# FP8 token transposes before the FFN, priority and ordering of the convolution matmuls, and a tighter phase schedule

A Trainium2 kernel in Tile, reviewed for correctness before it was run.

## The reference

~~~python
import numpy as np
import jax
import jax.numpy as jnp
def _softmax(x, axis=-1):
    return jax.nn.softmax(x, axis=axis)
def _gelu(x):
    return jax.nn.gelu(x, approximate=True)
def _silu(x):
    return jax.nn.silu(x)
def _sigmoid(x):
    return jax.nn.sigmoid(x)
def _layernorm(x, axis=-1, eps=1e-5):
    m = jnp.mean(x, axis=axis, keepdims=True)
    v = jnp.var(x, axis=axis, keepdims=True)
    return (x - m) / jnp.sqrt(v + eps)
def _scatter_add(tgt, idx, src, axis=0):
    return tgt.at[idx].add(src)
def _segment_sum(src, seg, n):
    return jax.ops.segment_sum(src, seg, n)
kernel_name = 'mk_conv_attn_hybrid_d2_conv_nhwc96_61e016'
def setup_inputs(seed: int = 0):
    np.random.seed(seed)
    _w = jnp.asarray
    def _rec_inputs():
        import jax
        import jax.numpy as jnp
        _gk = jax.random.key(seed)
        x = 7.572e-06 + 1 * jax.random.normal(jax.random.fold_in(_gk, 1), (32, 56, 56, 96), jnp.float32)
        return x
    x = _rec_inputs()
    def _L0_conv_setup():
        import jax, jax.numpy as jnp
        import numpy as np
        D_MODEL = 96
        RATIO = 2
        D_INNER = D_MODEL * RATIO
        D_CONV = 3
        LN_EPS = 1e-05
        key = jax.random.key(seed)
        k = jax.random.split(key, 6)
        B, H, W = (32, 56, 56)
        x = jax.random.normal(k[0], (B, H, W, D_MODEL), dtype=jnp.float32)
        ln_w = jnp.ones((D_MODEL,), jnp.float32)
        ln_b = jnp.zeros((D_MODEL,), jnp.float32)
        w_in = jax.random.normal(k[1], (D_MODEL, 2 * D_INNER), jnp.float32) * (1.0 / np.sqrt(D_MODEL))
        b_in = jnp.zeros((2 * D_INNER,), jnp.float32)
        conv_w = jax.random.normal(k[2], (D_CONV, D_CONV, D_INNER, D_MODEL), jnp.float32) * (1.0 / np.sqrt(D_CONV * D_CONV * D_INNER))
        conv_b = jnp.zeros((D_MODEL,), jnp.float32)
        return {'x': x, 'ln_w': ln_w, 'ln_b': ln_b, 'w_in': w_in, 'b_in': b_in, 'conv_w': conv_w, 'conv_b': conv_b}
    _L0_conv_all = _L0_conv_setup()
    _L0_conv_in = {k: v for k, v in _L0_conv_all.items() if k in ('ln_w', 'ln_b', 'w_in', 'b_in', 'conv_w', 'conv_b', )}
    del _L0_conv_all
    def _L1_attn_setup():
        import jax, jax.numpy as jnp
        import numpy as np
        B, N, C, H = (32, 4096, 96, 192)
        EPS = 1e-05
        def _bn(v, gamma, beta, mean, var):
            return (v - mean) * (gamma / jnp.sqrt(var + EPS)) + beta
        key = jax.random.key(seed)
        ks = jax.random.split(key, 8)
        s = 0.05
        return {'x': jax.random.normal(ks[0], (B, N, C), dtype=jnp.float32), 'w1': jax.random.normal(ks[1], (H, C), dtype=jnp.float32) * s, 'bn1_gamma': jnp.ones((H,), jnp.float32), 'bn1_beta': jnp.zeros((H,), jnp.float32), 'bn1_mean': jnp.zeros((H,), jnp.float32), 'bn1_var': jnp.ones((H,), jnp.float32), 'r': jax.random.normal(ks[2], (H, H), dtype=jnp.float32) * s, 'i': jax.random.normal(ks[3], (H, H), dtype=jnp.float32) * s, 'rb': jax.random.normal(ks[4], (H,), dtype=jnp.float32) * s, 'ib': jax.random.normal(ks[5], (H,), dtype=jnp.float32) * s, 'w2': jax.random.normal(ks[6], (C, H), dtype=jnp.float32) * s, 'bn2_gamma': jnp.ones((C,), jnp.float32), 'bn2_beta': jnp.zeros((C,), jnp.float32), 'bn2_mean': jnp.zeros((C,), jnp.float32), 'bn2_var': jnp.ones((C,), jnp.float32)}
    _L1_attn_all = _L1_attn_setup()
    _L1_attn_in = {k: v for k, v in _L1_attn_all.items() if k in ('w1', 'bn1_gamma', 'bn1_beta', 'bn1_mean', 'bn1_var', 'r', 'i', 'rb', 'ib', 'w2', 'bn2_gamma', 'bn2_beta', 'bn2_mean', 'bn2_var', )}
    del _L1_attn_all
    def _L1_ffn_setup():
        import jax, jax.numpy as jnp
        import numpy as np
        def _float_quantize(x, exp_bits, man_bits):
            bias = 2 ** (exp_bits - 1) - 1
            _, e = jnp.frexp(x)
            e = e - 1
            e = jnp.maximum(e, 1 - bias)
            scale = jnp.exp2((e - man_bits).astype(x.dtype))
            q = jnp.round(x / scale) * scale
            max_val = jnp.asarray((2.0 - 2.0 ** (-man_bits)) * 2.0 ** bias, x.dtype)
            q = jnp.where(jnp.abs(q) > max_val, jnp.sign(q) * jnp.inf, q)
            return jnp.where(x == 0, jnp.zeros_like(x), q)
        EXP_MUL, MAN_MUL = (5, 2)
        EXP_ACC, MAN_ACC = (5, 10)
        q_mul = lambda x: _float_quantize(x, EXP_MUL, MAN_MUL)
        q_acc = lambda x: _float_quantize(x, EXP_ACC, MAN_ACC)
        def _qlinear(x, W, b):
            y = q_acc(jnp.einsum('bsk,nk->bsn', q_mul(x), q_mul(W)))
            return q_acc(y + q_mul(b))
        key = jax.random.key(seed)
        ks = jax.random.split(key, 5)
        n_embd, hidden = (96, 4 * 96)
        B, S = (16, 4096)
        s_in = 1.0 / np.sqrt(n_embd)
        s_h = 1.0 / np.sqrt(hidden)
        return {'x': jax.random.normal(ks[0], (B, S, n_embd), jnp.float32), 'W1': jax.random.normal(ks[1], (hidden, n_embd), jnp.float32) * s_in, 'b1': jax.random.normal(ks[2], (hidden,), jnp.float32) * s_in, 'W2': jax.random.normal(ks[3], (n_embd, hidden), jnp.float32) * s_h, 'b2': jax.random.normal(ks[4], (n_embd,), jnp.float32) * s_h}
    _L1_ffn_all = _L1_ffn_setup()
    _L1_ffn_in = {k: v for k, v in _L1_ffn_all.items() if k in ('W1', 'b1', 'W2', 'b2', )}
    del _L1_ffn_all
    return {
        "x": x,
        "L0_conv_ln_w": _L0_conv_in["ln_w"],
        "L0_conv_ln_b": _L0_conv_in["ln_b"],
        "L0_conv_w_in": _L0_conv_in["w_in"],
        "L0_conv_b_in": _L0_conv_in["b_in"],
        "L0_conv_conv_w": _L0_conv_in["conv_w"],
        "L0_conv_conv_b": _L0_conv_in["conv_b"],
        "L1_attn_w1": _L1_attn_in["w1"],
        "L1_attn_bn1_gamma": _L1_attn_in["bn1_gamma"],
        "L1_attn_bn1_beta": _L1_attn_in["bn1_beta"],
        "L1_attn_bn1_mean": _L1_attn_in["bn1_mean"],
        "L1_attn_bn1_var": _L1_attn_in["bn1_var"],
        "L1_attn_r": _L1_attn_in["r"],
        "L1_attn_i": _L1_attn_in["i"],
        "L1_attn_rb": _L1_attn_in["rb"],
        "L1_attn_ib": _L1_attn_in["ib"],
        "L1_attn_w2": _L1_attn_in["w2"],
        "L1_attn_bn2_gamma": _L1_attn_in["bn2_gamma"],
        "L1_attn_bn2_beta": _L1_attn_in["bn2_beta"],
        "L1_attn_bn2_mean": _L1_attn_in["bn2_mean"],
        "L1_attn_bn2_var": _L1_attn_in["bn2_var"],
        "L1_ffn_W1": _L1_ffn_in["W1"],
        "L1_ffn_b1": _L1_ffn_in["b1"],
        "L1_ffn_W2": _L1_ffn_in["W2"],
        "L1_ffn_b2": _L1_ffn_in["b2"],
    }
def reference(x, L0_conv_ln_w, L0_conv_ln_b, L0_conv_w_in, L0_conv_b_in, L0_conv_conv_w, L0_conv_conv_b, L1_attn_w1, L1_attn_bn1_gamma, L1_attn_bn1_beta, L1_attn_bn1_mean, L1_attn_bn1_var, L1_attn_r, L1_attn_i, L1_attn_rb, L1_attn_ib, L1_attn_w2, L1_attn_bn2_gamma, L1_attn_bn2_beta, L1_attn_bn2_mean, L1_attn_bn2_var, L1_ffn_W1, L1_ffn_b1, L1_ffn_W2, L1_ffn_b2):
    import jax
    import jax.numpy as jnp
    def _L0_conv_ref(x, ln_w, ln_b, w_in, b_in, conv_w, conv_b):
        import jax, jax.numpy as jnp
        import numpy as np
        D_MODEL = 96
        RATIO = 2
        D_INNER = D_MODEL * RATIO
        D_CONV = 3
        LN_EPS = 1e-05
        mu = jnp.mean(x, axis=-1, keepdims=True)
        var = jnp.mean(jnp.square(x - mu), axis=-1, keepdims=True)
        h = (x - mu) * jax.lax.rsqrt(var + LN_EPS) * ln_w + ln_b
        xz = jnp.einsum('bhwc,cd->bhwd', h, w_in) + b_in
        x1, z = jnp.split(xz, 2, axis=-1)
        y = jax.lax.conv_general_dilated(x1, conv_w, window_strides=(1, 1), padding='SAME', dimension_numbers=('NHWC', 'HWIO', 'NHWC')) + conv_b
        return x + jax.nn.silu(y)
    def _L1_attn_ref(x, w1, bn1_gamma, bn1_beta, bn1_mean, bn1_var, r, i, rb, ib, w2, bn2_gamma, bn2_beta, bn2_mean, bn2_var):
        import jax, jax.numpy as jnp
        import numpy as np
        B, N, C, H = (32, 4096, 96, 192)
        EPS = 1e-05
        def _bn(v, gamma, beta, mean, var):
            return (v - mean) * (gamma / jnp.sqrt(var + EPS)) + beta
        h = jnp.einsum('bnc,hc->bnh', x, w1)
        h = jax.nn.relu(_bn(h, bn1_gamma, bn1_beta, bn1_mean, bn1_var))
        X = jnp.fft.fft(h, axis=1, norm='ortho')
        rd = jnp.diagonal(r)
        idg = jnp.diagonal(i)
        xr = jax.nn.relu(X.real * rd - X.imag * idg + rb)
        xi = jax.nn.relu(X.imag * rd + X.real * idg + ib)
        y = jnp.fft.ifft(xr + 1j * xi, axis=1, norm='ortho').real.astype(jnp.float32)
        o = jnp.einsum('bnh,ch->bnc', y, w2)
        return _bn(o, bn2_gamma, bn2_beta, bn2_mean, bn2_var)
    def _L1_ffn_ref(x, W1, b1, W2, b2):
        import jax, jax.numpy as jnp
        import numpy as np
        def _float_quantize(x, exp_bits, man_bits):
            bias = 2 ** (exp_bits - 1) - 1
            _, e = jnp.frexp(x)
            e = e - 1
            e = jnp.maximum(e, 1 - bias)
            scale = jnp.exp2((e - man_bits).astype(x.dtype))
            q = jnp.round(x / scale) * scale
            max_val = jnp.asarray((2.0 - 2.0 ** (-man_bits)) * 2.0 ** bias, x.dtype)
            q = jnp.where(jnp.abs(q) > max_val, jnp.sign(q) * jnp.inf, q)
            return jnp.where(x == 0, jnp.zeros_like(x), q)
        EXP_MUL, MAN_MUL = (5, 2)
        EXP_ACC, MAN_ACC = (5, 10)
        q_mul = lambda x: _float_quantize(x, EXP_MUL, MAN_MUL)
        q_acc = lambda x: _float_quantize(x, EXP_ACC, MAN_ACC)
        def _qlinear(x, W, b):
            y = q_acc(jnp.einsum('bsk,nk->bsn', q_mul(x), q_mul(W)))
            return q_acc(y + q_mul(b))
        h = jax.nn.relu(_qlinear(x, W1, b1))
        y = _qlinear(h, W2, b2)
        return y
    def _gn(v, G=32, eps=1e-5):
        B_, H_, W_, C_ = v.shape
        g = v.reshape(B_, H_, W_, G, C_ // G)
        m = jnp.mean(g, axis=(1, 2, 4), keepdims=True)
        s = jnp.var(g, axis=(1, 2, 4), keepdims=True)
        return ((g - m) / jnp.sqrt(s + eps)).reshape(v.shape)
    def _ln_c(v, eps=1e-6):
        m = jnp.mean(v, axis=-1, keepdims=True)
        s = jnp.var(v, axis=-1, keepdims=True)
        return (v - m) / jnp.sqrt(s + eps)
    def _ln_t(v, eps=1e-5):
        m = jnp.mean(v, axis=-1, keepdims=True)
        s = jnp.var(v, axis=-1, keepdims=True)
        return (v - m) / jnp.sqrt(s + eps)
    def _to_tokens(v):
        B_, H_, W_, C_ = v.shape
        return v.reshape(B_, H_ * W_, C_)
    def _from_tokens(t, like):
        return t.reshape(like.shape)
    x = _L0_conv_ref(x, L0_conv_ln_w, L0_conv_ln_b, L0_conv_w_in, L0_conv_b_in, L0_conv_conv_w, L0_conv_conv_b)
    t = _to_tokens(x)
    t = t + _L1_attn_ref(_ln_t(t), L1_attn_w1, L1_attn_bn1_gamma, L1_attn_bn1_beta, L1_attn_bn1_mean, L1_attn_bn1_var, L1_attn_r, L1_attn_i, L1_attn_rb, L1_attn_ib, L1_attn_w2, L1_attn_bn2_gamma, L1_attn_bn2_beta, L1_attn_bn2_mean, L1_attn_bn2_var)
    t = t + _L1_ffn_ref(_ln_t(t), L1_ffn_W1, L1_ffn_b1, L1_ffn_W2, L1_ffn_b2)
    x = _from_tokens(t, x)
    return x
~~~

## The kernel before

This version passed the check below.

~~~python
from contextlib import ExitStack
import numpy as np
import concourse.bass as bass
import concourse.tile as tile
from concourse import mybir
from concourse.masks import make_identity
from concourse._compat import with_exitstack
F32 = mybir.dt.float32
F16 = mybir.dt.float16
F8 = mybir.dt.float8e5
AF = mybir.ActivationFunctionType
ALU = mybir.AluOpType
AX = mybir.AxisListType
C = 96
HW = 56
N = HW * HW
N1, N2 = 112, 28
S = 56
NP = S // 2
PG = 4
NS = NP // PG
UNITS = ((0, 8), (8, 16), (16, 24), (24, 28))
H = 192
FF = 384
WG, WC = HW // 4, 6
PAIRS = ((1, 3), (2, 4), (0, 5))
G4 = 4
NG = N2 // G4
EPS = 1e-5
LN_CHUNKS = ((0, 8), (8, 16), (16, 24), (24, 28))
NT, CT = 4, N2 // 4
CB, NR = 32, 3
HALVES = ((0, 4), (4, NG))
ORDER = [CT * t + g for g in range(NG) for t in range(NT)]
LN_W, LN_B, B_IN, BN1, BN2, NPAR = 0, 1, 2, 4, 12, 16
RD, IDG, RB, IB = range(4)
def width(p):
    return 2 * N2 + (p < UNITS[0][1])
def first(p):
    return 2 * (2 * N2 * p + min(p, UNITS[0][1]))
@with_exitstack
def hybrid_kernel(ctx: ExitStack, tc: tile.TileContext, x, par, spar, cpar, w_in, conv_w, w1, w2, fw1, fb1, fw2, fb2, fa, fb, ib, ia, rows6, out):
    nc = tc.nc
    nb = x.shape[0]
    const = ctx.enter_context(tc.tile_pool(name="const", bufs=1))
    ident = const.tile([128, 128], F32, name="ident")
    make_identity(nc, ident)
    mhalf = const.tile([N1, N2], F32, name="mhalf")
    nc.gpsimd.memset(mhalf, -0.5)
    fa_sb = const.tile([N1, 112], F32, name="fa_sb")
    ia_sb = const.tile([113, N1], F32, name="ia_sb")
    fb_sb = const.tile([112, first(NP)], F32, name="fb_sb")
    ib_sb = const.tile([114, NP, 112], F32, name="ib_sb")
    par_sb = const.tile([C, NPAR], F32, name="par_sb")
    spar_sb = const.tile([128, 2, 4], F32, name="spar_sb")
    cpar_sb = const.tile([128, NR], F32, name="cpar_sb")
    wv = const.tile([C + 1, WC, 3, C], F32, name="wv")
    rows6_sb = const.tile([N1, 2 * WC * WG], F32, name="rows6_sb")
    w1a = const.tile([C + 1, H], F32, name="w1a")
    w2x = const.tile([128, C], F32, name="w2x")
    w2y = const.tile([128, 2, C], F32, name="w2y")
    w1q = const.tile([C, FF], F8, name="w1q")
    w2q = const.tile([128, 3, C], F8, name="w2q")
    b1q = const.tile([128, 3], F32, name="b1q")
    b2q = const.tile([N1, G4, C], F16, name="b2q")
    xas = [const.tile([N1, 8, C + 1], F32, name=f"xa{i}") for i in range(2)]
    img = const.tile([C + 1, 2, N2 + 2, WC, WG], F32, name="img")
    ys = [const.tile([113, G4, C], F32, name=f"y{i}") for i in range(4)]
    scal = const.tile([128, 3, 2], F32, name="scal")
    xnp = ctx.enter_context(tc.tile_pool(name="xnp", bufs=2))
    sums = ctx.enter_context(tc.tile_pool(name="sums", bufs=8))
    stp = ctx.enter_context(tc.tile_pool(name="stp", bufs=3))
    psum = ctx.enter_context(tc.tile_pool(name="psum", bufs=1, space=bass.MemoryType.PSUM))
    psq = ctx.enter_context(tc.tile_pool(name="psq", bufs=2, space=bass.MemoryType.PSUM))
    def stats(t, kind, b, i):
        n = t.shape[1]
        name = f"{kind}_{b}_{i}"
        st = stp.tile([N1, n, 3], F32, tag=f"st{kind}", name=f"st_{name}")
        for j in range(0, n, 2):
            nc.vector.bn_stats(
                st[:, j : j + 2].rearrange("p j s -> p (j s)"), t[:, j : j + 2, :C].rearrange("p j c -> p c j")
            )
        var = stp.tile([N1, n], F32, tag="var", name=f"var_{name}")
        nc.vector.tensor_scalar(var, st[:, :, 2], 1.0 / C, EPS, ALU.mult, ALU.add)
        rs = sums.tile([N1, n], F32, tag=f"rs{kind}", name=f"rs_{name}")
        nc.gpsimd.tensor_tensor(rs, var, mhalf[:, :n], ALU.pow)
        return st[:, :, 1], var, rs
    def to_channels(xs, b, g, kind):
        rows = xs.shape[2]
        ps = psum.tile([rows, G4, N1], F32, tag="tp", name=f"tp_{kind}_{b}_{g}")
        for j in range(G4):
            nc.tensor.transpose(ps[:, j, :], xs[:, j, :], ident[:N1, :N1])
        return ps
    def image(xa, b, g, t0):
        ps = psq.tile([C + 1, 2, 2, WC * WG], F32, tag="q", name=f"im_{b}_{g}_{t0}")
        for j in range(2):
            nc.tensor.matmul(ps[:, j], xa[:, j, :], rows6_sb, start=True, stop=True)
        j0 = CT * t0 + g + 1
        nc.scalar.copy(img[:, :, j0 : j0 + CT + 1 : CT].rearrange("c h j k g -> c j h (k g)"), ps)
    def conv(s, b, r, part):
        ps = s[part] = psq.tile([128, 2, 2, CT, WG], F32, tag="q", name=f"cv_{b}_{r}_{part}")
        for at, k in enumerate(PAIRS[part]):
            for dx in range(3):
                for t in range(NT):
                    cols = img[:, :, CT * t + dx : CT * (t + 1) + dx, k, :]
                    w = wv[:, k, dx, r * CB : (r + 1) * CB]
                    nc.tensor.matmul(ps[t * CB : (t + 1) * CB, at], w, cols, start=(dx == 0), stop=(dx == 2))
        if part == 0:
            m = s["m"] = work.tile([128, 2, 2, CT, WG], F32, tag="m", name=f"m_{b}_{r}")
            nc.scalar.copy(m, s.pop(0))
    def conv_sums(s, b, r):
        m, ps = s.pop("m"), s.pop(1)
        sd = s["sd"] = work.tile([128, 2, 2, 2, CT, WG], F32, tag="sd", name=f"sd_{b}_{r}")
        nc.vector.tensor_tensor(sd[:, 0], m, ps, ALU.add)
        nc.vector.tensor_tensor(sd[:, 1], m, ps, ALU.subtract)
        s["y"] = work.tile([128, CT, WG, 4, 2], F32, tag="s", name=f"s_{b}_{r}")
        conv_row(s, 1, 1, 2.0)
        conv_row(s, 2, 0, 4.0)
    def conv_row(s, row, at, scale):
        y = s["y"][:, :, :, row, :].rearrange("c j g h -> c h j g")
        nc.vector.scalar_tensor_tensor(y, s["sd"][:, at, 1], scale, s["sd"][:, at, 0], ALU.mult, ALU.add)
    def conv_silu(s, r):
        sd = s["sd"]
        nc.vector.tensor_tensor(sd[:, :, 0], s.pop(2), sd[:, :, 0], ALU.add)
        conv_row(s, 0, 0, 1.0)
        conv_row(s, 3, 1, 8.0)
        nc.scalar.activation(s["y"], s["y"], AF.Silu, bias=cpar_sb[:, r : r + 1])
    def to_tokens(s, b, r, half):
        g0, g1 = HALVES[half]
        pt = psq.tile([N1, g1 - g0, 128], F32, tag="q", name=f"st_{b}_{r}_{half}")
        for g in range(g0, g1):
            nc.tensor.transpose(pt[:, g - g0, :], s[:, g].rearrange("c r i h -> c (r i h)"), ident)
        return pt
    def channels(xs, b, g):
        ps = to_channels(xs, b, g, "n2")
        n2t = w3.tile([C + 1, G4, N1], F32, tag="n2t", name=f"n2t_{b}_{g}")
        nc.scalar.copy(n2t, ps)
        return n2t
    def product_a(n2t, rs, b, g, j2):
        ph = psum2.tile([N1, 2, H], F32, tag="c", name=f"ph_{b}_{g}_{j2}")
        for j in range(2):
            nc.tensor.matmul(ph[:, j, :], n2t[:, 2 * j2 + j, :], w1a, start=True, stop=True)
        h = work.tile([N1, 2, H], F32, tag="h", name=f"h_{b}_{g}_{j2}")
        for j in range(2):
            nc.scalar.activation(h[:, j], ph[:, j], AF.Relu, scale=rs[:, 2 * j2 + j : 2 * j2 + j + 1])
        return h
    def transform_a(h, u, b, g, j2):
        pa = psum2.tile([112, 2, H], F32, tag="b", name=f"pa_{b}_{g}_{j2}")
        nc.tensor.matmul(pa, fa_sb, h, start=True, stop=True)
        nc.scalar.copy(u[:, 2 * j2 : 2 * j2 + 2, :], pa)
    def forward(ats, b, m, u):
        p0, p1 = UNITS[m]
        w = width(p0)
        n = PG if u < 2 else (p1 - p0) // 2
        px = psum2.tile([128, n, 2, w], F32, tag="c", name=f"px_{b}_{m}_{u}")
        for j in range(n):
            for half in range(1 if u < 2 else 2):
                p = p0 + u * PG + j if u < 2 else p0 + half * n + j
                rows = slice(0, 128) if u < 2 else slice(64 * half, 64 * half + 64)
                lhs = ats[p // PG][:, p % PG, :128] if u < 2 else ats[p // PG][:, p % PG, 128:]
                nc.tensor.matmul(px[rows, j], lhs, fb_sb[:, first(p) : first(p + 1)], start=True, stop=True)
        i = int(u == 2)
        idg, ibi = spar_sb[:, i, IDG : IDG + 1], spar_sb[:, i, IB : IB + 1]
        re, im = px[:, :, 0, :], px[:, :, 1, :]
        av = work.tile([128, 3, n, w], F32, tag="av", name=f"av_{b}_{m}_{u}")
        nc.scalar.activation(av[:, 0], im, AF.Abs, scale=idg)
        nc.scalar.activation(av[:, 2], re, AF.Identity, scale=idg, bias=ibi)
        nc.scalar.activation(av[:, 1], re, AF.Relu, scale=scal[:, 0, i : i + 1], bias=scal[:, 1, i : i + 1])
        return px, av
    def parts(px, av, b, m, u):
        i = int(u == 2)
        rd, mrd = spar_sb[:, i, RD : RD + 1], scal[:, 2, i : i + 1]
        re, im = px[:, :, 0, :], px[:, :, 1, :]
        sv = work.tile(list(av.shape), F32, tag="sv", name=f"sv_{b}_{m}_{u}")
        nc.vector.scalar_tensor_tensor(sv[:, 0], re, rd, av[:, 0], ALU.mult, ALU.add)
        nc.vector.scalar_tensor_tensor(sv[:, 1], im, mrd, av[:, 2], ALU.mult, ALU.add)
        nc.scalar.activation(sv[:, 1], sv[:, 1], AF.Relu)
        nc.vector.scalar_tensor_tensor(sv[:, 2], im, rd, av[:, 2], ALU.mult, ALU.add)
        return sv
    def relus(sv, av, gt, u):
        i, n = int(u == 2), av.shape[2]
        rb = spar_sb[:, i, RB : RB + 1]
        nc.vector.scalar_tensor_tensor(gt[:, u, :n, 0, :], sv[:, 0], rb, av[:, 1], ALU.add, ALU.max)
        nc.vector.scalar_tensor_tensor(gt[:, u, :n, 1, :], sv[:, 2], 0.0, sv[:, 1], ALU.max, ALU.subtract)
    def four(m, j0):
        p0, p1 = UNITS[m]
        return [[p0 + half * (p1 - p0) // 2 + j0 + j for j in range(2)] for half in range(2)]
    def product_w2(gt, b, m, j0):
        k = 2 * width(UNITS[m][0])
        pg = psum2.tile([k, 2, 2, C], F32, tag="b", name=f"pg_{b}_{m}_{j0}")
        for j in range(2):
            lhs = gt[:, 2, j0 + j].rearrange("c r k -> c (r k)")
            nc.tensor.matmul(pg[:, :, j, :], lhs, w2y, start=True, stop=False, skip_group_check=True)
            for half in range(2):
                p = four(m, j0)[half][j] - UNITS[m][0]
                lhs = gt[:, p // PG, p % PG].rearrange("c r k -> c (r k)")
                nc.tensor.matmul(pg[:, half, j, :], lhs, w2x, start=False, stop=True, skip_group_check=True)
        gw = work.tile([k, 2, 2, C], F32, tag="gw", name=f"gw_{b}_{m}_{j0}")
        nc.scalar.copy(gw.rearrange("k h j c -> k (h j c)"), pg.rearrange("k h j c -> k (h j c)"))
        return gw
    def inverse(gw, b, m, j0):
        pe = psum2.tile([112, 2, 2, C], F32, tag="b", name=f"pe_{b}_{m}_{j0}")
        for half, ps in enumerate(four(m, j0)):
            for j, p in enumerate(ps):
                nc.tensor.matmul(pe[:, half, j, :], ib_sb[: gw.shape[0], p, :], gw[:, half, j, :], start=True, stop=True)
        es = work.tile([112, 2, 2, C], F32, tag="es", name=f"es_{b}_{m}_{j0}")
        nc.scalar.copy(es.rearrange("k h j c -> k (h j c)"), pe.rearrange("k h j c -> k (h j c)"))
        return es
    def transform_out(y, b, g):
        py = psum2.tile([N1, G4, C], F32, tag="c", name=f"py_{b}_{g}")
        nc.tensor.matmul(py, ia_sb, y, start=True, stop=True)
        return py
    def ffn_tokens(xs, b, g):
        ps = to_channels(xs, b, g, "n3")
        n3t = work.tile([C, G4 * N1], F8, tag="n3t", name=f"n3t_{b}_{g}")
        nc.scalar.copy(n3t, ps.rearrange("c j p -> c (j p)"), saturate=False)
        return n3t
    def ffn_in(n3t, b, g, k):
        pf = psum.tile([128, G4 * N1], F32, tag="a", name=f"pf_{b}_{g}_{k}")
        nc.tensor.matmul(pf, w1q[:, k * 128 : (k + 1) * 128], n3t, start=True, stop=True)
        h1 = w3.tile([128, G4 * N1], F16, tag="h1", name=f"h1_{b}_{g}_{k}")
        nc.scalar.copy(h1, pf)
        return h1
    def ffn_relu(h1, hq, b, g, k):
        h2 = w3.tile([128, G4 * N1], F16, tag="h2", name=f"h2_{b}_{g}_{k}")
        if b == nb - 1 and k:
            nc.scalar.activation(h2, h1, AF.Relu, bias=b1q[:, k : k + 1])
        else:
            nc.vector.tensor_scalar(h2, h1, b1q[:, k : k + 1], 0.0, ALU.add, ALU.max)
        nc.vector.tensor_copy(hq[:, k, :], h2, saturate=False)
    def ffn_out(hq, b, g):
        po = psum2.tile([N1, G4, C], F32, tag="b", name=f"po_{b}_{g}")
        for j in range(G4):
            for k in range(3):
                nc.tensor.matmul(
                    po[:, j, :], hq[:, k, j * N1 : (j + 1) * N1], w2q[:, k, :], start=(k == 0), stop=(k == 2)
                )
        y1 = work.tile([N1, G4, C], F16, tag="y1", name=f"y1_{b}_{g}")
        nc.scalar.copy(y1, po)
        return y1
    def ffn_add(y1, tg, b, g):
        y2 = work.tile([N1, G4, C], F16, tag="y2", name=f"y2_{b}_{g}")
        nc.vector.tensor_tensor(y2, y1, b2q, ALU.add)
        nc.vector.tensor_tensor(tg, tg, y2, ALU.add)
    class Image:
        def __init__(self, b):
            self.b = b
            self.tokens = x[b].rearrange("(p j) c -> p j c", j=N2)
            self.result = out[b].rearrange("(p j) c -> p j c", j=N2)
            self.t, self.s, self.n2t, self.hq = {}, {}, {}, {}
            self.u, self.at, self.gt, self.gw, self.held = {}, {}, {}, {}, {}
            self.xa, self.xc, self.rs, self.xl, self.y, self.norm = {}, {}, {}, {}, {}, {}
        def load(self, half):
            n = G4 * (HALVES[half][1] - HALVES[half][0])
            self.t[half] = tpool.tile([N1, n, C + 1], F32, tag=f"t{half}", name=f"t_{self.b}_{half}")
            j0 = G4 * HALVES[half][0]
            nc.sync.dma_start(self.t[half][:, :, :C], self.tokens[:, j0 : j0 + n, :])
        def chunk(self, i):
            j0, j1 = LN_CHUNKS[i]
            return self.t[i // 2][:, i % 2 * 8 : i % 2 * 8 + j1 - j0, :]
        def group(self, g):
            return self.t[g // 4][:, g % 4 * G4 : (g % 4 + 1) * G4, :]
    def ended(g):
        return [g // 2] if g % 2 or g == NG - 1 else []
    def fetch(im, i):
        j0, j1 = LN_CHUNKS[i]
        tag, bufs = ("xn", 2) if im.b == 0 and i == 3 else ("xl", 3)
        im.xl[i] = xnp.tile([N1, j1 - j0, C], F32, tag=tag, bufs=bufs, name=f"xl_{im.b}_{i}")
        nc.sync.dma_start(im.xl[i], im.tokens[:, j0:j1, :])
    def take_in(im, i):
        xl = im.xl.pop(i)
        n = xl.shape[1]
        _, _, rs = stats(xl, "a", im.b, i)
        im.xa[i] = xas[(im.b * len(LN_CHUNKS) + i) % len(xas)]
        nc.vector.tensor_tensor(im.xa[i][:, :n, :C], xl, rs.unsqueeze(2).to_broadcast([N1, n, C]), ALU.mult)
    def make_image(im, i, j):
        g, t0 = divmod(LN_CHUNKS[i][0] + j, NT)
        image(im.xa[i][:, j : j + 2], im.b, g, t0)
    def make_seam(im):
        nc.scalar.copy(img[:, 1, 0], img[:, 0, N2])
        nc.scalar.copy(img[:, 0, N2 + 1], img[:, 1, 1])
    def conv_part(im, r, part):
        if part == 0:
            im.s[r] = {}
        conv(im.s[r], im.b, r, part)
    def conv_first(im, r):
        conv_sums(im.s[r], im.b, r)
    def conv_last(im, r):
        conv_silu(im.s[r], r)
    def conv_tokens(im, r, half):
        im.held["st", r, half] = to_tokens(im.s[r]["y"], im.b, r, half)
    def conv_end(im, r, half):
        t = im.t[half][:, :, r * CB : (r + 1) * CB]
        st = im.held.pop(("st", r, half)).rearrange("p j (t c) -> p (j t) c", c=CB)
        nc.vector.tensor_tensor(t, st, t, ALU.add)
    def norm_b(im, i):
        im.rs[i] = stats(im.chunk(i), "b", im.b, i)
    def deviation(im, i):
        _, var, rs = im.rs[i]
        nc.vector.tensor_tensor(im.chunk(i)[:, :, C], var, rs, ALU.mult)
    def tokens_a(im, g):
        im.n2t[g] = channels(im.group(g), im.b, g)
    def forth(im, g, j2):
        rs = im.rs[g // 2][2][:, g % 2 * G4 : (g % 2 + 1) * G4]
        im.held["h", g, j2] = product_a(im.n2t[g], rs, im.b, g, j2)
    def forth_a(im, g, j2):
        if g + j2 == 0:
            im.da = dram.tile([N2, 112, H], F32, tag="da", name=f"da_{im.b}")
        if j2 == 0:
            im.u[g] = w3.tile([112, G4, H], F32, tag="u", name=f"u_{im.b}_{g}")
        transform_a(im.held.pop(("h", g, j2)), im.u[g], im.b, g, j2)
    def store_a(im, g):
        nc.sync.dma_start(im.da[g * G4 : (g + 1) * G4].rearrange("n m c -> m n c"), im.u.pop(g))
    def fetch_a(im, g):
        if g < NS:
            im.at[g] = w3.tile([112, PG, H], F32, tag="at", name=f"at_{im.b}_{g}")
            rows = im.da.rearrange("n (k p) c -> (n k) p c", p=NP)
            nc.sync.dma_start(im.at[g], rows[:, g * PG : (g + 1) * PG, :])
    def second(im, m, u):
        im.held["px", m, u] = forward(im.at, im.b, m, u)
        if u == 2:
            for g in range(UNITS[m][0] // PG, UNITS[m][1] // PG):
                im.at.pop(g)
    def second_parts(im, m, u):
        px, av = im.held.pop(("px", m, u))
        im.held["sv", m, u] = parts(px, av, im.b, m, u), av
    def second_relus(im, m, u):
        if u == 0:
            w = width(UNITS[m][0])
            im.gt[m] = work.tile([128, 3, PG, 2, w], F32, tag="gt", name=f"gt_{im.b}_{m}")
        relus(*im.held.pop(("sv", m, u)), im.gt[m], u)
    def second_w2(im, m, j0):
        im.gw[m, j0] = product_w2(im.gt[m], im.b, m, j0)
    def second_back(im, m, j0):
        if m + j0 == 0:
            im.de = dram.tile([NP, 112, C], F32, tag="de", name=f"de_{im.b}")
        im.held["es", m, j0] = inverse(im.gw.pop((m, j0)), im.b, m, j0)
    def store_back(im, m, j0):
        p0, p1 = UNITS[m]
        es = im.held.pop(("es", m, j0))
        rows = im.de[p0:p1].rearrange("(h j) m c -> m h j c", h=2)
        for half in range(2):
            nc.sync.dma_start(rows[:, half, j0 : j0 + 2], es[:, half])
    def fetch_y(im, g):
        if g < NG:
            im.y[g] = ys[(im.b * NG + g) % len(ys)]
            rows = im.de.rearrange("p (k n) c -> (p k) n c", n=N2)
            nc.sync.dma_start(im.y[g][:112], rows[:, g * G4 : (g + 1) * G4, :])
    def back(im, g):
        im.held["py", g] = transform_out(im.y.pop(g), im.b, g)
    def back_end(im, g):
        tg = im.group(g)[:, :, :C]
        nc.vector.tensor_tensor(tg, im.held.pop(("py", g)), tg, ALU.add)
        for i in ended(g):
            mu, _, rs = stats(im.chunk(i), "c", im.b, i)
            im.norm[i] = mu, None, rs
    def normal(im, g, j):
        i = g // 2
        if j == 0:
            im.xc[g] = xnp.tile([N1, G4, C], F32, tag="xn", name=f"xn_{im.b}_{g}")
        mu, _, rs = im.norm[i]
        xc = im.xc[g]
        for j in (j, j + 1):
            at = g % 2 * G4 + j
            nc.vector.tensor_scalar(xc[:, j], im.chunk(i)[:, at, :C], mu[:, at : at + 1], rs[:, at : at + 1], ALU.subtract, ALU.mult)
    def ffn_start(im, g):
        im.held["n3", g] = ffn_tokens(im.xc.pop(g), im.b, g)
    def ffn_first(im, g, k):
        im.held["h1", g, k] = ffn_in(im.held["n3", g], im.b, g, k)
    def ffn_middle(im, g, k):
        if k == 0:
            im.hq[g] = w3.tile([128, 3, G4 * N1], F8, tag="hq", name=f"hq_{im.b}_{g}")
        ffn_relu(im.held.pop(("h1", g, k)), im.hq[g], im.b, g, k)
    def ffn_second(im, g):
        im.held["y1", g] = ffn_out(im.hq.pop(g), im.b, g)
    def ffn_end(im, g):
        ffn_add(im.held.pop(("y1", g)), im.group(g)[:, :, :C], im.b, g)
    def store(im, g):
        nc.sync.dma_start(im.result[:, g * G4 : (g + 1) * G4, :], im.group(g)[:, :, :C])
    order = []
    def plan(b):
        im = Image(b)
        def put(when, f, *args):
            order.append((8 * b + when, len(order), lambda: f(im, *args)))
        for i, (j0, j1) in enumerate(LN_CHUNKS):
            at = CONV - 2.45 + 0.7 * i
            put(at - (2.8 if b else 12), fetch, i)
            put(at - 0.55, take_in, i)
            for j in range(0, j1 - j0, 2):
                put(at + 0.08 * j, make_image, i, j)
            put(CONV + 5.7 + 1.5 * i, norm_b, i)
            put(FIRST + 2 * i - 0.6, deviation, i)
        put(CONV - 0.1, make_seam)
        put(CONV, load, 0)
        put(CONV + 1.25, load, 1)
        for r in range(NR):
            at = CONV + 1.85 * r
            for part, when in enumerate((0, 0.5, 1.1)):
                put(at + when, conv_part, r, part)
            put(at + 0.72, conv_first, r)
            put(at + 1.32, conv_last, r)
            for half in range(2):
                put(at + 1.72 + 0.23 * half, conv_tokens, r, half)
                put(at + 1.87 + 0.23 * half, conv_end, r, half)
        for g in range(NG):
            at = FIRST + g
            put(at - 0.35, tokens_a, g)
            for j2 in range(2):
                put(at + 0.15 + 0.6 * j2, forth, g, j2)
                put(at + 0.42 + 0.58 * j2, forth_a, g, j2)
            put(at + 1.2, store_a, g)
            at = BACK + g
            put(max(BACK - 0.6, at - 2.9), fetch_y, g)
            put(at, back, g)
            put(at + 0.15, back_end, g)
            at = FFN + g
            put(at - 0.7, normal, g, 0)
            put(at - 0.55, normal, g, 2)
            put(at - 0.35, ffn_start, g)
            for k in range(3):
                put(at + 0.28 * k, ffn_first, g, k)
                put(at + 0.28 * k + 0.17, ffn_middle, g, k)
            put(at + 1.0, ffn_second, g)
            put(at + 1.15, ffn_end, g)
            put(at + 1.5, store, g)
        for g in range(NS):
            put(max(FIRST + 7.4, g - (1.4 if g % 2 else 2.2)), fetch_a, g)
        for m, (p0, p1) in enumerate(UNITS):
            both = p1 - p0 > PG
            for at, u in ((0, 0), (0.62, 1), (1.25, 2)) if both else ((0, 0), (0.62, 2)):
                at += 2 * m + (0.14 if m + u == 0 else 0)
                put(at, second, m, u)
                put(at + 0.22, second_parts, m, u)
                put(at + 0.42, second_relus, m, u)
            for j0 in range(0, (p1 - p0) // 2, 2):
                at = 2 * m + (2 if both else 1.3) + 0.2 * j0
                put(at, second_w2, m, j0)
                put(at + 0.2, second_back, m, j0)
                put(at + 0.4, store_back, m, j0)
    def load(im, half):
        im.load(half)
    CONV, FIRST, BACK, FFN = -14.7, -8, 8.5, 10.85
    for b in range(nb):
        plan(b)
    order.sort(key=lambda step: step[:2])
    def run(until):
        while order and order[0][0] < until:
            order.pop(0)[2]()
    for xa in xas:
        nc.gpsimd.memset(xa[:, :, C : C + 1], 1.0)
    nc.gpsimd.memset(img[:, 0, 0], 0.0)
    nc.gpsimd.memset(img[:, 1, N2 + 1], 0.0)
    nc.scalar.dma_start(rows6_sb, rows6)
    run(CONV)
    with tc.tile_pool(name="setup", bufs=1) as sp, tc.tile_pool(
        name="setup_ps", bufs=2, space=bass.MemoryType.PSUM
    ) as spp:
        nc.sync.dma_start(par_sb, par)
        nc.sync.dma_start(spar_sb, spar)
        nc.sync.dma_start(cpar_sb, cpar)
        win = sp.tile([C, H], F32, name="win")
        nc.sync.dma_start(win, w_in)
        cw = sp.tile([C, 2, 9, C], F32, name="cw")
        for g in range(2):
            nc.scalar.dma_start(cw[:, g], conv_w.rearrange("k (g d) o -> g d k o", g=2)[g])
        centre = sp.tile([C, C], F32, name="centre")
        nc.vector.tensor_scalar(centre, ident[:C, :C], -1.0 / C, None, ALU.add)
        diag = sp.tile([C, C + 1], F32, name="diag")
        nc.vector.tensor_scalar(diag[:, :C], centre, par_sb[:, LN_W : LN_W + 1], None, ALU.mult)
        nc.vector.tensor_copy(diag[:, C : C + 1], par_sb[:, LN_B : LN_B + 1])
        wt = sp.tile([C, 2, C + 1], F32, name="wt")
        for g in range(2):
            ps = spp.tile([128, 512], F32, tag="ps", name=f"ps_wt{g}")
            nc.tensor.matmul(ps[:C, : C + 1], win[:, g * C : (g + 1) * C], diag, start=True, stop=True)
            nc.vector.tensor_copy(wt[:, g, :], ps[:C, : C + 1])
            nc.vector.tensor_tensor(
                wt[:, g, C : C + 1], wt[:, g, C : C + 1], par_sb[:, B_IN + g : B_IN + g + 1], ALU.add
            )
        weff = sp.tile([C + 1, 9, C], F32, name="weff")
        for k in range(9):
            ps = spp.tile([128, 512], F32, tag="ps", name=f"ps_we{k}")
            for g in range(2):
                nc.tensor.matmul(ps[: C + 1, :C], wt[:, g, :], cw[:, g, k, :], start=(g == 0), stop=(g == 1))
            nc.vector.tensor_copy(weff[:, k, :], ps[: C + 1, :C])
        r0, r1, r2 = (weff[:, 3 * y : 3 * y + 3, :] for y in range(3))
        even = sp.tile([C + 1, 3, C], F32, name="even")
        nc.vector.tensor_scalar(wv[:, 0], r0, 0.25, None, ALU.mult)
        nc.vector.tensor_copy(wv[:, 5], r2)
        for k, s0, s1 in ((1, -1.0 / 6, -1.0 / 6), (3, 1.0 / 24, 1.0 / 12)):
            nc.vector.tensor_scalar(even, r0, s0, None, ALU.mult)
            nc.vector.scalar_tensor_tensor(even, r2, s0 if k == 1 else 4 * s0, even, ALU.mult, ALU.add)
            nc.vector.scalar_tensor_tensor(wv[:, k], r1, s1, even, ALU.mult, ALU.add)
            nc.vector.scalar_tensor_tensor(wv[:, k + 1], r1, -s1, even, ALU.mult, ALU.add)
        def bn_fold(scale, bias, at, n):
            p = par_sb[:, at : at + 4 * n]
            nc.vector.tensor_scalar(scale, p[:, 3 * n : 4 * n], EPS, None, ALU.add)
            nc.gpsimd.tensor_tensor(scale, scale, mhalf[:C, :n], ALU.pow)
            nc.vector.tensor_tensor(scale, scale, p[:, 0:n], ALU.mult)
            nc.vector.tensor_tensor(bias, p[:, 2 * n : 3 * n], scale, ALU.mult)
            nc.vector.tensor_tensor(bias, p[:, n : 2 * n], bias, ALU.subtract)
        s1 = sp.tile([C, 2], F32, name="s1")
        o1 = sp.tile([C, 2], F32, name="o1")
        bn_fold(s1, o1, BN1, 2)
        w1s = sp.tile([C, 2, C + 1], F32, name="w1s")
        nc.sync.dma_start(w1s[:, :, :C], w1.rearrange("(g h) c -> h g c", g=2))
        for g in range(2):
            nc.vector.tensor_scalar(w1s[:, g, :C], w1s[:, g, :C], s1[:, g : g + 1], None, ALU.mult)
            nc.vector.tensor_copy(w1s[:, g, C : C + 1], o1[:, g : g + 1])
            ps = spp.tile([128, 512], F32, tag="ps", name=f"ps_w1{g}")
            nc.tensor.transpose(ps[: C + 1, :C], w1s[:, g, :], ident[:C, :C])
            nc.vector.tensor_copy(w1a[:, g * C : (g + 1) * C], ps[: C + 1, :C])
        ps = spp.tile([128, 512], F32, tag="ps", name="ps_w1c")
        nc.tensor.matmul(ps[:C, :H], centre, w1a[:C], start=True, stop=True)
        nc.vector.tensor_copy(w1a[:C], ps[:C, :H])
        s2 = sp.tile([C, 1], F32, name="s2")
        o2 = sp.tile([C, 1], F32, name="o2")
        bn_fold(s2, o2, BN2, 1)
        w2s = sp.tile([C, 256], F32, name="w2s")
        nc.sync.dma_start(w2s[:, :H], w2)
        nc.vector.tensor_scalar(w2s[:, :H], w2s[:, :H], s2, None, ALU.mult)
        nc.vector.tensor_copy(w2s[:, H:], w2s[:, 128:H])
        nc.vector.memset(w2y, 0.0)
        for g in range(2):
            ps = spp.tile([128, 512], F32, tag="ps", name=f"ps_w2{g}")
            nc.tensor.transpose(ps[:, :C], w2s[:, g * 128 : (g + 1) * 128], ident[:C, :C])
            if g == 0:
                nc.vector.tensor_copy(w2x, ps[:, :C])
            else:
                for i in range(2):
                    nc.vector.tensor_copy(w2y[64 * i : 64 * i + 64, i, :], ps[64 * i : 64 * i + 64, :C])
        ps = spp.tile([128, 512], F32, tag="ps", name="ps_o2")
        nc.tensor.transpose(ps[:1, :C], o2, ident[:C, :C])
        row = sp.tile([1, G4, C], F32, name="row")
        for i in range(G4):
            nc.vector.tensor_copy(row[:, i, :], ps[:1, :C])
        for y in ys:
            nc.sync.dma_start(y[112:113], row)
        nc.vector.tensor_scalar(scal[:, 0, :], spar_sb[:, :, RD], 2.0, None, ALU.mult)
        nc.vector.tensor_scalar(scal[:, 1, :], spar_sb[:, :, RB], 2.0, None, ALU.mult)
        nc.vector.tensor_scalar(scal[:, 2, :], spar_sb[:, :, RD], -1.0, None, ALU.mult)
        f1 = sp.tile([128, 3, C], F32, name="f1")
        nc.sync.dma_start(f1, fw1.rearrange("(k h) c -> h k c", k=3))
        f2 = sp.tile([C, FF], F32, name="f2")
        nc.sync.dma_start(f2, fw2)
        for k in range(3):
            ps = spp.tile([128, 512], F32, tag="ps", name=f"ps_f1{k}")
            nc.tensor.transpose(ps[:C, :128], f1[:, k, :], ident)
            nc.vector.tensor_copy(w1q[:, k * 128 : (k + 1) * 128], ps[:C, :128], saturate=False)
            ps = spp.tile([128, 512], F32, tag="ps", name=f"ps_f2{k}")
            nc.tensor.transpose(ps[:128, :C], f2[:, k * 128 : (k + 1) * 128], ident[:C, :C])
            nc.vector.tensor_copy(w2q[:, k, :], ps[:128, :C], saturate=False)
        b1 = sp.tile([128, 3], F32, name="b1")
        nc.sync.dma_start(b1, fb1)
        b18 = sp.tile([128, 3], F8, name="b18")
        nc.vector.tensor_copy(b18, b1, saturate=False)
        nc.vector.tensor_copy(b1q, b18)
        b2 = sp.tile([N1, C], F32, name="b2")
        nc.sync.dma_start(b2, fb2.partition_broadcast(N1).squeeze(1))
        b28 = sp.tile([N1, C], F8, name="b28")
        nc.vector.tensor_copy(b28, b2, saturate=False)
        for i in range(G4):
            nc.vector.tensor_copy(b2q[:, i, :], b28)
        nc.sync.dma_start(fa_sb, fa)
        nc.sync.dma_start(ia_sb, ia)
        nc.sync.dma_start(fb_sb, fb)
        nc.scalar.dma_start(ib_sb, ib)
    tpool = ctx.enter_context(tc.tile_pool(name="tpool", bufs=4))
    work = ctx.enter_context(tc.tile_pool(name="work", bufs=2))
    w3 = ctx.enter_context(tc.tile_pool(name="w3", bufs=3))
    psum2 = ctx.enter_context(tc.tile_pool(name="psum2", bufs=2, space=bass.MemoryType.PSUM))
    dram = ctx.enter_context(tc.tile_pool(name="dram", bufs=2, space=bass.MemoryType.DRAM))
    run(8 * nb + 24)
def dft_tables():
    n1 = np.arange(N1)
    s = np.arange(S)
    th = 2 * np.pi * np.outer(n1, s) / N1
    fa = np.stack([np.cos(th), -np.sin(th)], -1)
    fa[:, 0, 1] = np.cos(np.pi * n1)
    fa = fa.reshape(N1, NP, 2, 2).transpose(0, 2, 3, 1)
    w = np.stack([np.cos(th), -np.sin(th)], -1)
    w[:, 0, 1] = np.cos(np.pi * n1)
    ia = np.concatenate([w.transpose(1, 2, 0).reshape(2 * S, N1), np.ones((1, N1))])
    n2 = np.arange(N2)
    fb = np.zeros((N2, 2, 2, first(NP)))
    ib = np.zeros((114, NP, 2, 2, N2))
    for p in range(NP):
        f, v = np.zeros((N2, 2, 2, 2, width(p))), np.zeros((2, width(p), 2, 2, N2))
        for at in range(width(p)):
            q, k2 = divmod(at, N2)
            k1 = 2 * p + q
            lone = None
            if p == 0 and q != 1:
                lone = int(q == 0 and k2 >= N2 // 2)
                k1, k2 = lone * S, N2 // 2 if q else k2 - lone * N2 // 2
            elif q == 2:
                continue
            k = k1 + N1 * k2
            ph = 2 * np.pi * (k * n2 % N) / N
            co, si = np.cos(ph) / HW, np.sin(ph) / HW
            if k == 0 or 2 * k == N:
                si = np.zeros(N2)
            once = 0.5 if k == 0 or 2 * k == N else 1.0
            if lone is None:
                f[:, q, 0, 0, at], f[:, q, 1, 0, at] = co, si
                f[:, q, 0, 1, at], f[:, q, 1, 1, at] = -si, co
                v[0, at, q, 0], v[1, at, q, 0] = co, -si
                v[0, at, q, 1], v[1, at, q, 1] = si, co
            else:
                f[:, 0, lone, 0, at], f[:, 0, lone, 1, at] = co, -si
                v[0, at, 0, lone], v[1, at, 0, lone] = once * co, -si
        fb[..., first(p) : first(p + 1)] = f.reshape(N2, 2, 2, -1)
        ib[: 2 * width(p), p] = v.reshape(-1, 2, 2, N2)
    sums = np.array(
        [
            [4, 0, -5, 0, 1, 0],
            [0, -4, -4, 1, 1, 0],
            [0, 4, -4, -1, 1, 0],
            [0, -2, -1, 2, 1, 0],
            [0, 2, -1, -2, 1, 0],
            [0, 4, 0, -5, 0, 1],
        ]
    )
    rows6 = np.zeros((HW, 2, 2, WC, WG))
    for g in range(WG):
        for i in range(6):
            r = 4 * g + i - 1
            if 0 <= r < HW:
                for h in range(2):
                    rows6[r, h, h, :, g] = sums[:, i]
    fb, ib = fb[ORDER], ib[..., ORDER]
    tables = fa.reshape(N1, 112), fb.reshape(112, -1), ib.reshape(114, NP, 112), ia, rows6.reshape(N1, -1)
    return [np.ascontiguousarray(a, np.float32) for a in tables]
def kernel(**inputs):
    import concourse.bacc as bacc
    from concourse.bass_utils import run_bass_kernel_spmd
    a = {k: np.asarray(v) for k, v in inputs.items()}
    nb = a["x"].shape[0]
    def halves(v):
        return v.reshape(2, C).T
    par = [a["L0_conv_ln_w"], a["L0_conv_ln_b"], halves(a["L0_conv_b_in"][:H])]
    par += [halves(a[f"L1_attn_bn1_{k}"]) for k in ("gamma", "beta", "mean", "var")]
    par += [a[f"L1_attn_bn2_{k}"] for k in ("gamma", "beta", "mean", "var")]
    spar = [np.diagonal(a["L1_attn_r"]), np.diagonal(a["L1_attn_i"]), a["L1_attn_rb"], a["L1_attn_ib"]]
    spar = [np.stack([v[:128], np.tile(v[128:], 2)], 1) for v in spar]
    fa, fb, ib, ia, rows6 = dft_tables()
    arrays = {
        "x": a["x"].reshape(nb, N1, N2, C)[:, :, ORDER].reshape(nb, N, C),
        "par": np.concatenate([v.reshape(C, -1) for v in par], 1),
        "spar": np.stack(spar, 2),
        "cpar": np.tile(a["L0_conv_conv_b"].reshape(NR, 1, CB), (1, NT, 1)).reshape(NR, 128).T,
        "w_in": a["L0_conv_w_in"][:, :H],
        "conv_w": a["L0_conv_conv_w"].reshape(9, H, C),
        "w1": a["L1_attn_w1"],
        "w2": a["L1_attn_w2"],
        "fw1": a["L1_ffn_W1"],
        "fb1": a["L1_ffn_b1"].reshape(3, 128).T,
        "fw2": a["L1_ffn_W2"],
        "fb2": a["L1_ffn_b2"].reshape(1, C),
        "fa": fa,
        "fb": fb,
        "ib": ib,
        "ia": ia,
        "rows6": rows6,
    }
    nc = bacc.Bacc("TRN2", target_bir_lowering=False, num_devices=1)
    feed, args = {}, []
    for name, v in arrays.items():
        v = np.ascontiguousarray(v)
        feed[f"in_{name}"] = v
        args.append(nc.dram_tensor(f"in_{name}", v.shape, mybir.dt.from_np(v.dtype), kind="ExternalInput").ap())
    args.append(nc.dram_tensor("out_0", (nb, N, C), F32, kind="ExternalOutput").ap())
    with tile.TileContext(nc, schedule_with_timeline_sim=True) as tc:
        hybrid_kernel(tc, *args)
    r = run_bass_kernel_spmd(nc, [feed], core_ids=[0])
    out = r.results[0]["out_0"].reshape(nb, N1, N2, C)
    return out[:, :, np.argsort(ORDER)].reshape(nb, HW, HW, C)
~~~

## The change

The change quantises the normalised FFN input to FP8 directly in the VectorE normalisation, then transposes it with a cheap FP8 matmul against an FP8 identity instead of an fp32 transpose. The convolution's matmuls, apart from the first of each tile, are raised in priority and kept in program order so that each burst runs on TensorE without being broken up. The phase offsets `CONV`, `FIRST`, `BACK` and `FFN` and the time of the first `fetch_y` move earlier in the software pipeline.

~~~diff
--- before.py
+++ after.py
@@ -44,8 +44,10 @@
     nb = x.shape[0]
     const = ctx.enter_context(tc.tile_pool(name="const", bufs=1))
     ident = const.tile([128, 128], F32, name="ident")
     make_identity(nc, ident)
+    ident8 = const.tile([N1, N1], F8, name="ident8")
+    nc.vector.tensor_copy(ident8, ident[:N1, :N1], saturate=False)
     mhalf = const.tile([N1, N2], F32, name="mhalf")
     nc.gpsimd.memset(mhalf, -0.5)
     fa_sb = const.tile([N1, 112], F32, name="fa_sb")
     ia_sb = const.tile([113, N1], F32, name="ia_sb")
@@ -88,9 +90,12 @@
     def to_channels(xs, b, g, kind):
         rows = xs.shape[2]
         ps = psum.tile([rows, G4, N1], F32, tag="tp", name=f"tp_{kind}_{b}_{g}")
         for j in range(G4):
-            nc.tensor.transpose(ps[:, j, :], xs[:, j, :], ident[:N1, :N1])
+            if xs.dtype == F8:
+                nc.tensor.matmul(ps[:, j, :], xs[:, j, :], ident8, start=True, stop=True)
+            else:
+                nc.tensor.transpose(ps[:, j, :], xs[:, j, :], ident[:N1, :N1])
         return ps
     def image(xa, b, g, t0):
         ps = psq.tile([C + 1, 2, 2, WC * WG], F32, tag="q", name=f"im_{b}_{g}_{t0}")
         for j in range(2):
@@ -103,9 +108,14 @@
             for dx in range(3):
                 for t in range(NT):
                     cols = img[:, :, CT * t + dx : CT * (t + 1) + dx, k, :]
                     w = wv[:, k, dx, r * CB : (r + 1) * CB]
-                    nc.tensor.matmul(ps[t * CB : (t + 1) * CB, at], w, cols, start=(dx == 0), stop=(dx == 2))
+                    args = ps[t * CB : (t + 1) * CB, at], w, cols
+                    if at + dx + t == 0:
+                        nc.tensor.matmul(*args, start=True, stop=False)
+                        continue
+                    with tc.high_priority():
+                        tc.keep_in_program_order(nc.tensor.matmul(*args, start=(dx == 0), stop=(dx == 2)))
         if part == 0:
             m = s["m"] = work.tile([128, 2, 2, CT, WG], F32, tag="m", name=f"m_{b}_{r}")
             nc.scalar.copy(m, s.pop(0))
     def conv_sums(s, b, r):
@@ -356,14 +366,14 @@
             im.norm[i] = mu, None, rs
     def normal(im, g, j):
         i = g // 2
         if j == 0:
-            im.xc[g] = xnp.tile([N1, G4, C], F32, tag="xn", name=f"xn_{im.b}_{g}")
+            im.xc[g] = xnp.tile([N1, G4, C], F8, tag="xn", name=f"xn_{im.b}_{g}")
         mu, _, rs = im.norm[i]
         xc = im.xc[g]
         for j in (j, j + 1):
             at = g % 2 * G4 + j
-            nc.vector.tensor_scalar(xc[:, j], im.chunk(i)[:, at, :C], mu[:, at : at + 1], rs[:, at : at + 1], ALU.subtract, ALU.mult)
+            nc.vector.tensor_scalar(xc[:, j], im.chunk(i)[:, at, :C], mu[:, at : at + 1], rs[:, at : at + 1], ALU.subtract, ALU.mult, saturate=False)
     def ffn_start(im, g):
         im.held["n3", g] = ffn_tokens(im.xc.pop(g), im.b, g)
     def ffn_first(im, g, k):
         im.held["h1", g, k] = ffn_in(im.held["n3", g], im.b, g, k)
@@ -409,9 +419,9 @@
                 put(at + 0.15 + 0.6 * j2, forth, g, j2)
                 put(at + 0.42 + 0.58 * j2, forth_a, g, j2)
             put(at + 1.2, store_a, g)
             at = BACK + g
-            put(max(BACK - 0.6, at - 2.9), fetch_y, g)
+            put(max(7.8, at - 2.9), fetch_y, g)
             put(at, back, g)
             put(at + 0.15, back_end, g)
             at = FFN + g
             put(at - 0.7, normal, g, 0)
@@ -438,9 +448,9 @@
                 put(at + 0.2, second_back, m, j0)
                 put(at + 0.4, store_back, m, j0)
     def load(im, half):
         im.load(half)
-    CONV, FIRST, BACK, FFN = -14.7, -8, 8.5, 10.85
+    CONV, FIRST, BACK, FFN = -14.95, -8.25, 8.3, 10.65
     for b in range(nb):
         plan(b)
     order.sort(key=lambda step: step[:2])
     def run(until):
~~~

## The check

The check is the build for the chip, then a run in the instruction-level simulator with its race detector on. The run must end, and the outputs must be finite and agree with the reference within bounds. The ways it can end:

A. it passes
B. a data race: two accesses to the same memory (SBUF, PSUM or DRAM) that nothing orders, a PSUM bank conflict among them
C. a semaphore race: a wait that different increments can meet, or an increment or clear that is not ordered with a wait and can change what the wait sees
D. deadlock or hang: instructions wait on each other for ever, whether the build finds the cycle, the simulator stops, or the run times out
E. NaN or inf turns up in an output or on the way
F. wrong values: finite, but they differ from the reference by more than the check allows
G. a read of memory that was never written or still holds another tile's data, or an access out of bounds
H. the build refuses the kernel: no space, an operand or instruction that the hardware rules do not allow, or a check of the builder such as low-precision accumulation
I. the chip stops the program with an error

## The review, before the run

**Convolution accumulation (doubtful, worked out).** One `ps` bank holds eight groups, one for each `at` and `t`. On trn2 a `start` matmul clears the written-bits of the whole 2 KiB bank in the quadrants it writes (Trainium skill, "PSUM — Partial Sum Buffer"). The `at=1, dx=0, t` matmul must therefore follow `at=0, dx=2, t`.

- `keep_in_program_order` covers 23 of the 24 matmuls, so that order holds.
- The uncovered matmul is `at=dx=t=0`. `dx=1, t=0` overlaps its output, which forces it first in quadrant 0. If `t=1..3, dx=0` overtook it, they would write other quadrants only.
- The flags of that first matmul, `start=True, stop=False`, equal the old ones.

**Slots under the new order.** Kept order can deadlock if a PE instruction waits for a slot whose reader needs a later PE instruction.

- `q` (2 slots): the worst overlap is `st` half 0 (+1.72 to +1.87) with the next part 0 (+1.85), which makes two. At the image boundary, `st` and the immediately drained `image` tile also make two.
- `c` (2 slots): `px` 1.25–1.47 and `py` 1.3–1.45 make two, and `ph` comes at 1.5. The same holds near 0.3, 3.3 and 5.3.
- `b`, `a` and `tp` are drained in the step that fills them.
- `var` (3 slots): `norm_b(3)` at 3.25 is read at 5.15, with one other allocation between. Safe.
- `at` (3 slots): the next image's first fetch is at −0.85, after the previous image's last use at −1.38. Safe.

**Shifted schedule against data.** Tile derives dependencies from emission order, so each producer must be emitted first.

- Last `store_back`: 6 + 1.3 + 0.4 = 7.7. First `fetch_y`: 7.8. The margin is 0.1, but the order is right.
- Last `store_a`: FIRST + 7.2 = −1.05. First `fetch_a`: FIRST + 7.4 = −0.85. Safe.
- `t1` with 4 buffers: the last store is at 10.65 + 6 + 1.5 = 18.15. The load four images later is at −14.95 + 1.25 + 32 = 18.3. Safe.
- `t0`: 15.15 against 17.05. Safe.
- `ys` (four tiles): `fetch_y(4)` at 9.4 follows `back(0)` at 8.3. The next image's first fetch is at 15.8, after every `back`. Safe.
- `CONV`–`FIRST` and `BACK`–`FFN` distances are unchanged, so orders inside each pair stay as they were.

**FP8 path.** `matmul(ps[:, j, :], xs[:, j, :], ident8)` has K=112, M=96, N=112 and gives `xs.T` in fp32 PSUM. Four such outputs take 1792 bytes of one bank. Each has its own `start`, and nothing accumulates across them.

Both operands are `float8e5`, a pairing the FFN already uses. The rounding still happens once, from VectorE's fp32 result. The later `scalar.copy` to F8 is exact. Normalised values are far from e5m2 overflow, so no inf meets a zero of the identity.

`ident8` is written by `tensor_copy` from `ident` before any use, and Tile orders the two. The `xn` tag now mixes an F32 `xl` of 1536 bytes with an F8 `xc` of 384 bytes. The slot takes the larger size.

**SBUF space.** Per partition, with 32-byte padding:

- const: 70464 with `ident8`
- `xnp`: 12288
- `sums` and `stp`: 1728
- `tpool`: 43520
- `work`: 50816
- `w3`: 33216

The total is 211904 before the change and 212032 after it. The usable space is about 208 KiB, some 212,800 bytes (Trainium skill, "SBUF — State Buffer"), so about 800 bytes remain. It is tight but fits. PSUM stays at 2 + 2 + 4 = 8 banks.

**Builder.** `tensor_scalar(..., saturate=False)` uses an argument seen until now only on copies. `keep_in_program_order` and `high_priority` are also new here. No code shown confirms or contradicts these calls.

**Least trust:** the priority and order region in `conv`, followed by the new keyword on `tensor_scalar`.

Chances: A 0.78, B 0.02, C 0.01, D 0.07, E 0.01, F 0.03, G 0.02, H 0.05, I 0.01.

Forecast: A

## The result

The version passed the check. It also gave the right result on a Trainium2 chip.

## An earlier try

An earlier version of this change produced NaN or inf:

~~~text
NonfiniteError: de_4_6876 has 6144 nan elements, 14.285714285714285%
~~~

From that version to this one:

~~~diff
--- before.py
+++ after.py
@@ -420,7 +420,7 @@
                 put(at + 0.42 + 0.58 * j2, forth_a, g, j2)
             put(at + 1.2, store_a, g)
             at = BACK + g
-            put(max(BACK - 0.6, at - 2.9), fetch_y, g)
+            put(max(7.8, at - 2.9), fetch_y, g)
             put(at, back, g)
             put(at + 0.15, back_end, g)
             at = FFN + g
~~~

## Which parts matter

Each of these was run through the same check:

- the change without its part at lines 92 to 92 (from `nc.tensor.transpose(ps[:, j, :], xs[:, j, :], ident[:N1, :N1])`) of the kernel before: was refused by the build ("AssertionError: matmul: lhsT has dtype dt.float8e5 and rhs dt.float32; when either input is float32 or float32r both must have the same dtype (the compiler back end fails NEFF generation with NCC_IBIR034 "Mixing of 32-bit and non-32-bit Matmult inputs not supported"); tensor_copy one operand into a tile of the other's dtype /   line 391, in <lambda>: order.append((8 * b + when, len(order), lambda: f(im, *args))) /   line 374, in ffn_start: im.held["n3", g] = ffn_tokens(im.xc.pop(g), im.b, g)")
- the change without its part at lines 107 to 107 (from `nc.tensor.matmul(ps[t * CB : (t + 1) * CB, at], w, cols, start=(dx == `) of the kernel before: passed the check

## Why

**The fetch of the inverse transform decided this change.** `store_back` writes DRAM tile `de` and `fetch_y` reads it. Tile derives the dependency from the order of emission, and `order.sort(key=lambda step: step[:2])` sets that order.

The last `store_back` (m=3, j0=0) sits at 6 + 1.3 + 0.4 = 7.7. The kernel before fetched first at 8.5 − 0.6 = 7.9. The passing version says `put(max(7.8, at - 2.9), fetch_y, g)`, a margin of 0.1, far above rounding error at every image's offset.

**The earlier try shows the slip.** It kept `BACK - 0.6` with BACK at 8.3, so both steps fell at 7.7.

- In double precision 8.3 − 0.6 lands one unit above 6 + 1.3 + 0.4. With `8 * b` added, the two keys stay apart for b = 0 to 3. At b = 4 both round to the same number.
- The tie goes to `len(order)`. `plan` puts `fetch_y` in the `NG` loop, before the loop over `UNITS`, so the fetch is emitted first and nothing makes it wait for the store.
- The message agrees: `de_4_6876 has 6144 nan elements, 14.285714285714285%`. One fetch reads 112 × 4 × 96 = 43008 elements. The last unit owns 4 of the 28 pairs, each giving 4 × 4 × 96 = 1536 of them, so 6144 are missing.

The diff from that try to the passing version holds only this line, so the line is decisive. The per-image rounding is worked out by hand; it agrees with the message, which names the tile of image 4, but no other run tests it.

**The FP8 transpose.** `nc.tensor.matmul(ps[:, j, :], xs[:, j, :], ident8, start=True, stop=True)` uses two `float8e5` operands and writes fp32 PSUM. Each output is one input value times 1, so the later copy to F8 rounds nothing again. Rounding now happens in `normal`, with `saturate=False` as the old copy had.

The branch is needed: with the old line, the build refused the kernel because "lhsT has dtype dt.float8e5 and rhs dt.float32". Using `nc.tensor.transpose` with `ident8` was not run.

**The convolution matmuls.** Each `ps` holds 2 × 196 fp32 = 1568 bytes, one bank with groups for two values of `at` in each quadrant. A `start` for `at=1` before the last `at=0` matmul of that quadrant would clear the partial sum's written-bits, and that matmul would overwrite instead of add.

The new code pins 23 of the 24 matmuls. The first keeps its old flags, `start=True, stop=False`, and shares its output with `dx=1, t=0`. The run without this part passed, so the explicit order is not what makes the values right. Tile already keeps two matmuls into one bank of a tensor in queue order.

**The other shifts.** `CONV` and `FIRST` move by 0.25 together; `BACK` and `FFN` move by 0.2 together. Orders inside each pair stand. The pairs moved against the fixed `UNITS` steps, and `store_back` to `fetch_y` was the tight crossing.

**Not settled.** No run gives the bytes of SBUF left, or takes back the phase offsets one by one; the 7.8 is tested by the earlier try alone. The effect of the priority on speed is not shown.

## On a chip

This version also gave the right result on a Trainium2 chip, so the question is closed for that run. One thing a simulator pass alone may leave open is the written-bit state that an earlier kernel left in PSUM (Trainium skill, "PSUM — Partial Sum Buffer"); by the code, every group of the changed convolution and FP8 matmuls opens with `start=True`, which removes that dependence.

## The review in hindsight

The forecast was right. The step that decided it was putting numbers on the shifted schedule: "Last `store_back`: 6 + 1.3 + 0.4 = 7.7. First `fetch_y`: 7.8. The margin is 0.1, but the order is right." That is the crossing where the earlier try failed. The checks of the FP8 operand pairing and of the unchanged first-matmul flags also held.

The ranking was weaker. "**Least trust:** the priority and order region in `conv`" points at a part that can be removed without changing the verdict, though that run shows only that the part is not needed, not that adding it carried no risk. The 0.1 margin was named and rightly found to be in order, but it was left out of the least trusted parts. Evaluating the replaced expression `BACK - 0.6` with the new BACK would have given 7.7, a tie with the last store in exact arithmetic and, in doubles, at image 4. The tie-break on `len(order)` favours the fetch, so the new BACK needs a first fetch after 7.7, which the constant 7.8 gives.

The review counted slots under the kept order and left the new builder calls open. The build accepted them. Its SBUF byte total is consistent with the pass, but no run confirms the figure.

## What to carry to other kernels

When a kernel emits its steps by sorting on a time key, recompute every producer and consumer key after an offset moves, above all where one side is fixed and the other is relative. Treat equal keys of a producer and its consumer as a fault: the tie-break may emit the reader first, and with float keys the tie may appear only at a later trip, as it did here at image 4. When a tile's dtype changes to FP8, follow it to every matmul and change the partner operand too, since the build refuses a mix with float32.
